# A change to a kernel

A Trainium2 kernel in raw Bass. Each change is traced through the code before it is run; then its result is given, and at the end why.

## The inputs

From the reference program:

~~~python
kernel_name = 'mk_flamingo_gated_d2_seqx_r4_f86d08'
~~~

The reference program's inputs, by name, type and shape:

~~~text
x: float32 [16, 100, 256]
ctx_768: float32 [16, 361, 192]
g_xattn: float32 [2]
g_ffn: float32 [2]
L0_xattn_Wq: float32 [256, 256]
L0_xattn_bq: float32 [256]
L0_xattn_Wk: float32 [192, 256]
L0_xattn_bk: float32 [256]
L0_xattn_Wv: float32 [192, 256]
L0_xattn_bv: float32 [256]
L0_xattn_W1: float32 [256, 512]
L0_xattn_b1: float32 [512]
L0_xattn_W2: float32 [512, 256]
L0_xattn_b2: float32 [256]
L0_ffn_Wq: float32 [256, 512]
L0_ffn_bq: float32 [512]
L0_ffn_bn_gamma: float32 [64]
L0_ffn_bn_beta: float32 [64]
L0_ffn_sub_key0: float32 [32, 32]
L0_ffn_sub_key1: float32 [32, 32]
L0_ffn_expert_down: float32 [256, 256]
L0_ffn_expert_up: float32 [256, 256]
L1_xattn_Wq: float32 [256, 512]
L1_xattn_Wk: float32 [192, 512]
L1_xattn_Wv: float32 [192, 512]
L1_xattn_Wo: float32 [512, 256]
L1_xattn_bo: float32 [256]
L1_ffn_w1: float32 [8, 256, 1024]
L1_ffn_w2: float32 [8, 1024, 256]
~~~

## The kernel

This version passes the check below. Parts that the changes do not touch are left out, as marked.

~~~python
from contextlib import ExitStack
import concourse.bass as bass
from concourse import mybir
F32 = mybir.dt.float32
BF16 = mybir.dt.bfloat16
F32R = mybir.dt.float32r
ALU = mybir.AluOpType
ACT = mybir.ActivationFunctionType
AX = mybir.AxisListType
B, S, D = 16, 100, 256
M, DC = 361, 192
DT = DC - 128
# ... lines 13 to 15 left out
H1, D1 = 8, 64
HID = 512
MSTART = [0, 128, M - 128]
OVERLAP = 2 * 128 - MSTART[2]
TOP, NKEY, NEXP = 4, 32, 256
WK = B * 4
EPS = 1e-5
TINY = 1e-24
def program(nc, x, ctxT, g_xattn, g_ffn, Wq0, bq0, Wk0, bk0, Wv0, bv0, W1, b1, W2, b2, Wqf, bqf, gamma, beta,
            key0, key1, downT, up, Wq1, Wk1, Wv1, Wo1, bo1, w1T, w2, out):
    with ExitStack() as stack:
# ... lines 27 to 31 left out
        def bank(n, *dims, parts=128, dt=F32):
            size = 1
            for d in dims:
                size *= d
            ap = psum[0:parts, n, 0:size] if dt == F32 else psum[0:parts, n, :].bitcast(dt)[:, 0:size]
            if len(dims) == 1:
                return ap
            names = " ".join("abc"[:len(dims)])
            return ap.rearrange(f"p ({names}) -> p {names}", **{n: d for n, d in zip("abc", dims)})
# ... lines 41 to 48 left out
        ident = sb("ident", [128, 128]); identb = sb("identb", [128, 128], BF16)
# ... lines 50 to 59 left out
        xs = sb("xs", [S, B, D])
        hidden = sb("hidden", [S, B, NEXP])
        qall = sb("qall", [128, 4, B * S])
        qstat = sb("qstat", [128, 4, B, 6])
        prod = sb("prod", [128, 2, D])
# ... lines 65 to 67 left out
        xl = sb("xl", [S, 2, D]); xT = sb("xT", [128, 2, S]); xT2 = sb("xT2", [128, 2, S])
        mx = sb("mx", [S, H0]); parts = sb("parts", [S, 2, 96], BF16); mxb = sb("mxb", [96, 2, 8, S], BF16)
        prob = sb("prob", [128, 2, 3, 4, S])
# ... lines 71 to 82 left out
        v0 = sb1("v0", [128, 3, H0, 32])
# ... lines 84 to 101 left out
        def need(eng, s, value):
            if not isinstance(value, int) or value > 0:
                eng.wait_ge(s, value)
# ... lines 105 to 140 left out
        def load_context(eng, b, done):
            eng.dma_start(ctx[:, 0, 0:M], ctxT[b, 0:128, :]).then_inc(done, 16)
            for i in range(2):
                eng.dma_start(ctx[64 * i:64 * i + 64, 1, 0:M], ctxT[b, 128:DC, :]).then_inc(done, 16)
        wstage = qall[:].rearrange("p c n -> p (c n)")[:, 0:2 * 1536].rearrange("p (k n) -> p k n", k=2)
        with nc.Block() as block:
            @block.sync
            def _(sp):
                sp.dma_start(xs[:], x.rearrange("b s d -> s b d")).then_inc(x_loaded, 16)
# ... lines 150 to 189 left out
                def next_context(b):
                    sp.wait_ge(ctx_lo, b)
                    sp.wait_ge(ctx_mix, b)
                    load_context(sp, b, ctx_loaded)
# ... lines 194 to 209 left out
            def _(pool):
# ... lines 211 to 214 left out
                nc.gpsimd.memset(ctx[:, :, M:MP], 0.0).then_inc(padded, 1)
# ... lines 216 to 237 left out
                for i in range(2):
                    nc.gpsimd.tensor_tensor(quads[:, i, :], quads[:, i, :], quads[:, i + 2, :], ALU.add).then_inc(halves, 1)
                pool.wait_ge(halves, 2)
                nc.gpsimd.tensor_tensor(pairmask[:], quads[:, 0, :], quads[:, 1, :], ALU.add).then_inc(halves, 1)
# ... lines 242 to 247 left out
                nc.gpsimd.tensor_scalar(gb2[:], b2b[:], tgate[0:S, 0:1], None, ALU.mult).then_inc(consts_ready, 1)
                nc.gpsimd.tensor_scalar(gbo[:], bo1b[:], tgate[0:S, 1:2], None, ALU.mult).then_inc(consts_ready, 1)
                nc.gpsimd.tensor_scalar(bv0m[:], bv0b[:], lastmask[:], None, ALU.mult).then_inc(consts_ready, 1)
                pool.wait_ge(consts_ready, 6)
                def root1(b):
                    pool.wait_ge(ln1_var, b + 1)
                    nc.gpsimd.tensor_tensor(vare[:, 0, :], mv[:, 0, 1:2], eps[:], ALU.add).then_inc(ln1_eps, 1)
                    pool.wait_ge(ln1_eps, b + 1)
                    nc.gpsimd.tensor_tensor(rstd[:, 0, :], vare[:, 0, :], half[0:S, :], ALU.pow).then_inc(ln1_rstd, 1)
                def bias_residual(b):
                    pool.wait_ge(xl1_ready, b + 1)
                    nc.gpsimd.tensor_tensor(xs[:, b, :], xs[:, b, :], gb2[:], ALU.add).then_inc(biased, 1)
                def mask_queries(b):
                    bk, n = ring("q", b - 1)
                    pool.wait_ge(ring_free[bk], n + 1)
                    nc.gpsimd.tensor_tensor(
                        qm[:], qT[:].unsqueeze(2).broadcast_to([128, 2, 2, S]),
                        pairmask[:].unsqueeze(1).unsqueeze(3).broadcast_to([128, 2, 2, S]), ALU.mult).then_inc(q_masked, 1)
                    pool.wait_ge(q_hi, b + 1)
                    nc.gpsimd.tensor_tensor(qlo[:], qm[:], qhi[:].bitcast(F32), ALU.subtract).then_inc(q_lo, 1)
                def step(b, p, attn, after, more):
# ... lines 269 to 271 left out
                    if after:
                        t = b - 1
                        pool.wait_ge(ln2_var, t + 1)
                        nc.gpsimd.tensor_tensor(vare[:, 1, :], mv[:, 1, 1:2], eps[:], ALU.add).then_inc(ln2_eps, 1)
# ... lines 276 to 286 left out
            def _(act):
                act.wait_ge(loaded, NLOADED)
                nc.scalar.activation(tgate[:], gate[:], ACT.Tanh).then_inc(gates_ready, 1)
# ... lines 290 to 293 left out
                def drain_tail(name, b, dst, src, func=ACT.Copy):
# ... lines 295 to 300 left out
                def drain_xT(b):
                    bk, n = ring("xT", b - 1)
                    act.wait_ge(ring_full[bk], n + 1)
                    nc.scalar.activation(xT[:], bank(bk, 2, S), ACT.Copy).then_inc(ring_free[bk], 1)
# ... lines 305 to 307 left out
                def step(b, p, attn, after, more):
                    t = b - 1
                    if after:
                        drain_tail("oT", t, oT[:, 0:2, :], bank(7, 2, S))
# ... lines 312 to 319 left out
                    if after:
                        drain_tail("x2T", t, xT2[:], bank(7, 2, S))
# ... lines 322 to 324 left out
                    if after:
                        drain_tail("down", t, hidden[:, t, :], bank(7, NEXP, parts=S))
                    if attn:
                        for i in range(12):
                            sb_, n = stb(f"t{i}", b)
                            act.wait_ge(st_full[sb_], n + 1)
                            nc.scalar.activation(prob[:, i // 3 % 2, i % 3, :, :], bank(4 + sb_, 4, S), ACT.Exp,
                                                 scale=D0 ** -0.5).then_inc(st_free[sb_], 1)
# ... lines 333 to 335 left out
                        nc.scalar.activation(oTp[:], bank(6, 4, S), ACT.Copy).then_inc(o_free, 1)
# ... lines 337 to 343 left out
            def _(dve):
# ... lines 345 to 355 left out
                def norm(b, k, stat_sem, var_sem, rstd_sem, ready):
                    carry()
                    nc.vector.bn_stats(stat[:, k, :], xs[:, b, :]).then_inc(stat_sem, 1)
                    dve.wait_ge(stat_sem, b + 1)
                    carry()
                    nc.vector.bn_aggr(mv[:, k, :], stat[:, k, :]).then_inc(var_sem, 1)
                def norm_apply(b, k, rstd_sem, ready):
                    dve.wait_ge(rstd_sem, b + 1)
                    nc.vector.tensor_scalar(xl[:, k, :], xs[:, b, :], mv[:, k, 0:1], rstd[:, k, :], ALU.subtract,
                                            ALU.mult).then_inc(ready, 1)
                def key_remainder(b, c):
                    bk, n = ring(f"k{c}", b - 1)
                    dve.wait_ge(k_hi, 2 * b + c + 1)
                    nc.vector.scalar_tensor_tensor(klo[:, c, :], bank(bk, MP), bk0s[:, c:c + 1], khi[:, c, :].bitcast(F32),
                                                   ALU.add, ALU.subtract).then_inc(ring_free[bk], 1)
                def bias_queries(b):
                    bk, n = ring("q", b - 1)
                    dve.wait_ge(ring_full[bk], n + 1)
                    nc.vector.tensor_tensor(qT[:], bank(bk, 2, S), bq0s[:].unsqueeze(2).broadcast_to([128, 2, S]),
                                            ALU.add).then_inc(ring_free[bk], 1)
                def step(b, p, attn, after, more):
                    t = b - 1
                    def drain_values(mc):
# ... lines 379 to 381 left out
                        if mc < 2:
                            nc.vector.tensor_tensor(v0[:, mc, :, 0:D0], src, bv0b[:].rearrange("p (h d) -> p h d", h=H0),
                                                    ALU.add).then_inc(ring_free[bk], 1)
                        else:
                            nc.vector.scalar_tensor_tensor(v0[:, mc, :, 0:D0], src, lastmask[:],
                                                           bv0m[:].rearrange("p (h d) -> p h d", h=H0), ALU.mult,
                                                           ALU.add).then_inc(ring_free[bk], 1)
                    def maxima(i):
                        bk, n = ring(f"s{i}", b)
                        dve.wait_ge(ring_full[bk], n + 1)
                        nc.vector.reduce_max(mx[:, i:i + 1], bank(bk, M, parts=S), AX.X).then_inc(ring_free[bk], 1)
                    def split(c):
# ... lines 394 to 396 left out
                        nc.vector.tensor_copy(parts[:, c, 0:8], mx[:, 8 * c:8 * c + 8]).then_inc(parts_hi, 1)
# ... lines 398 to 400 left out
                    def spread(c):
                        dve.wait_ge(tail_full, tail(f"m{c}", t) + 1)
                        nc.vector.tensor_tensor(mxb[:, c, :, :],
                                                bank(7, S, parts=96, dt=BF16).unsqueeze(1).broadcast_to([96, 8, S]),
                                                partmask[:].unsqueeze(2).broadcast_to([96, 8, S]), ALU.mult).then_inc(tail_free, 1)
                    if attn:
                        drain_values(0)
                    if after:
# ... lines 409 to 412 left out
                        nc.vector.tensor_tensor(o[:, 0:D].rearrange("p (h d) -> p h d", h=H0), nat[:, :, 0:D0],
                                                rden[:].unsqueeze(2).broadcast_to([S, H0, D0]), ALU.mult).then_inc(tail_free, 1)
# ... lines 415 to 419 left out
                    if after:
                        dve.wait_ge(tail_full, tail("h", t) + 1)
                        nc.vector.tensor_tensor(h[:], bank(7, HID, parts=S), b1b[:], ALU.add).then_inc(tail_free, 1)
# ... lines 423 to 425 left out
                    if attn:
                        bk, n = ring("prod", b)
                        dve.wait_ge(ring_full[bk], n + 1)
                        if isinstance(b, int) and b == 0:
                            nc.vector.tensor_copy(prod[:], bank(bk, 2, D)).then_inc(ring_free[bk], 1)
                        else:
                            nc.vector.tensor_tensor(prod[:], bank(bk, 2, D), prod[:], ALU.add).then_inc(ring_free[bk], 1)
# ... lines 433 to 435 left out
                    if after:
                        dve.wait_ge(tail_full, tail("y", t) + 1)
                        dve.wait_ge(biased, t + 1)
                        nc.vector.scalar_tensor_tensor(xs[:, t, :], bank(7, D, parts=S), tgate[0:S, 0:1], xs[:, t, :],
                                                       ALU.mult, ALU.add).then_inc(tail_free, 1)
# ... lines 441 to 459 left out
                    if after:
                        dve.wait_ge(tail_full, tail("qf", t) + 1)
                        nc.vector.tensor_tensor(qall[:, :, bass.ts(t, S)], bank(7, 4, S), bqfs[:].unsqueeze(2).broadcast_to([128, 4, S]),
                                                ALU.add).then_inc(tail_free, 1)
# ... lines 464 to 486 left out
            def _(pe):
# ... lines 488 to 520 left out
                def step(b, p, attn, after, more):
# ... lines 522 to 524 left out
                    def scores(*heads):
                        for i in heads:
                            bk, n = ring(f"s{i}", b)
                            need(pe, ring_free[bk], n)
                            c, hd = divmod(i, 8)
                            nc.tensor.matmul(bank(bk, MP, parts=S), qstack[:, p, c, hd // 2, hd % 2, :], kstack[:, p, c, hd // 2, :],
                                             start=True, stop=True).then_inc(ring_full[bk], 1)
                    def put_parts(c):
                        open_tail(f"m{c}")
                        pe.wait_ge(parts_ready, 2 * b + c + 1)
                        nc.tensor.transpose(bank(7, S, parts=96, dt=BF16), parts[:, c, :], identb[0:S, 0:S]).then_inc(tail_full, 1)
                    def tscores(i):
                        g, mc = divmod(i, 3)
                        c = g // 2
                        hs = slice(4 * (g % 2), 4 * (g % 2) + 4)
                        if mc == 0 and g % 2 == 0:
                            pe.wait_ge(tail_free, tail(f"m{c}", t) + 1)
                        k, n = stb(f"t{i}", b)
                        need(pe, st_free[k], n)
                        dst = bank(4 + k, 4 * S)
                        nc.tensor.matmul(dst, negones[:], mxb[:, c, hs, :].rearrange("p h s -> p (h s)"), start=True, stop=False)
                        for a in range(2):
                            q = 2 * (g % 2) + a
                            last = nc.tensor.matmul(dst[:, 2 * S * a:2 * S * a + 2 * S], kstack[:, p, c, q, chunk[mc]],
                                                    qstack[:, p, c, q, :, :].rearrange("p a s -> p (a s)"), start=False, stop=a == 1)
                        last.then_inc(st_full[k], 1)
                    def values(i):
                        g, mc = divmod(i, 3)
# ... lines 553 to 561 left out
                    def values_of(mc):
                        project(f"v{mc}", b, lambda k: bank(k, D), [(cparts[:, x, chunk[mc]], wctx[:, w, VAL0]) for w, x in PASSES])
# ... lines 564 to 626 left out
                    if after:
                        open_tail("qf")
                        for mo in range(4):
                            for k in range(2):
                                last = nc.tensor.matmul(bank(7, 4, S)[:, mo, :], wqf[:, k, 128 * mo:128 * mo + 128], xT2[:, k, :],
                                                        start=k == 0, stop=k == 1)
                        last.then_inc(tail_full, 1)
                    if attn:
                        scores(10, 11)
                    if more:
                        transpose_x(b + 1)
                    if after:
                        open_tail("down")
                        for k in range(2):
                            last = nc.tensor.matmul(bank(7, NEXP, parts=S), xT2[:, k, :], downs[:, k, :], start=k == 0, stop=k == 1)
                        last.then_inc(tail_full, 1)
                    if attn:
                        scores(12)
                    if more:
                        queries(b + 1)
                    if attn:
                        put_parts(0)
                        scores(13, 14, 15)
                        for mc in range(3):
                            bk, n = ring(f"v{mc}", b)
                            pe.wait_ge(ring_free[bk], n + 1)
                        for i in range(12):
                            if i == 4:
                                put_parts(1)
                            tscores(i)
# ... lines 657 to 670 left out
        ups = sb("ups", [128, 2, D]); wq1 = sb("wq1", [128, 2, HID]); wo1 = sb("wo1", [128, 4, D])
# ... lines 672 to 675 left out
        with nc.Block() as block:
            @block.sync
            def _(sp):
                for w, src in ((ups, up), (wq1, Wq1), (wo1, Wo1)):
# ... lines 680 to 682 left out
            def _(act):
                nc.scalar.activation(hidden[:], hidden[:], ACT.Gelu).then_inc(gelu_done, 1)
                act.wait_ge(gelu_done, 1)
            @block.tensor
            def _(pe):
# ... lines 688 to 692 left out
                nc.tensor.transpose(bank(2, 128), keyd[:], ident[:]).then_inc(keyT_full, 1)
            @block.gpsimd
            def _(pool):
# ... lines 696 to 698 left out
                nc.gpsimd.tensor_scalar(varq[:], varq[:], EPS, None, ALU.add).then_inc(rstdq_eps, 1)
# ... lines 700 to 702 left out
            def _(dve):
# ... lines 704 to 712 left out
                then(nc.vector.reduce_sum(mean[:], bank(0, 4), AX.X))
                then(nc.vector.tensor_scalar(dev[:], agg[:, :, 0], mean[:], None, ALU.subtract))
                then(nc.vector.tensor_tensor(dev[:], dev[:], dev[:], ALU.mult))
                then(nc.vector.tensor_tensor(spreads[:], dev[:], agg[:, :, 1], ALU.add))
                then(nc.vector.tensor_tensor(keysq[:], keys[:], keys[:], ALU.mult))
                then(nc.vector.reduce_sum(keyn[:], keysq[:], AX.X))
                nc.vector.tensor_scalar(keyn[:], keyn[:], TINY, None, ALU.max).then_inc(keyn_ready, 1)
                then(nc.vector.memset(keyd[:], 0.0))
                dve.wait_ge(spread_summed, 1)
                nc.vector.reduce_sum(varq[:], bank(1, 4), AX.X).then_inc(varq_ready, 1)
                dve.wait_ge(keyr_ready, 1)
                for i in range(4):
                    q = slice(32 * i, 32 * i + 32)
                    nc.vector.tensor_scalar(keyd[q, q], keys[q, :], keyr[q, :], None, ALU.mult).then_inc(keyd_ready, 1)
                dve.wait_ge(rstdq_ready, 1)
                then(nc.vector.tensor_tensor(qscale[:], rstdq[:], gam[:], ALU.mult))
                then(nc.vector.tensor_tensor(mean[:], mean[:], qscale[:], ALU.mult))
# ... lines 730 to 732 left out
        kT1 = sb("kT1", [128, 4, M]); v1 = sb("v1", [128, 3, H1, D1 + 1]); qz1 = sb("qz1", [128, 4, 2, S])
        rden1 = sb("rden1", [S, H1])
        qn = sb("qn", [128, 4, S]); qsq = sb("qsq", [128, 4, S]); n2s = sb("n2s", [S, 16]); rn = sb("rn", [S, 16])
# ... lines 736 to 738 left out
        prb = sb("prb", [S, 8, 2, NKEY]); outer = sb("outer", [S, 8, NEXP]); wt = sb("wt", [S, NEXP]); beyond = sb("beyond", [S, 1])
        gw = sb("gw", [S, NEXP]); gT = sb("gT", [128, 2, S])
        ctx3_loaded = sem("ctx3_loaded"); ctx3_hi = sem("ctx3_hi"); ctx3_lo = sem("ctx3_lo"); ctx3_mix = sem("ctx3_mix")
        masks_ready = sem("masks_ready"); v1_ones = sem("v1_ones"); stored = sem("stored")
        a_full = [sem(f"a_full{i}") for i in range(2)]
        a_free = [sem(f"a_free{i}") for i in range(2)]
        t_full = [sem(f"t_full{i}") for i in range(2)]
        t_free = [sem(f"t_free{i}") for i in range(2)]
        pv_full = [sem(f"pv_full{i}") for i in range(2)]
        pv_free = [sem(f"pv_free{i}") for i in range(2)]
        f_full = sem("f_full"); f_free = sem("f_free"); r_full = sem("r_full"); r_free = sem("r_free")
        ln3_stat = sem("ln3_stat"); ln3_var = sem("ln3_var"); ln3_eps = sem("ln3_eps"); ln3_rstd = sem("ln3_rstd"); xl3_ready = sem("xl3_ready")
        ln4_stat = sem("ln4_stat"); ln4_var = sem("ln4_var"); ln4_eps = sem("ln4_eps"); ln4_rstd = sem("ln4_rstd"); xl4_ready = sem("xl4_ready")
        hi3 = sem("parts_hi3"); parts3 = sem("parts_ready3"); biased3 = sem("biased3"); rden1_ready = sem("rden1_ready")
        qn_ready = sem("qn_ready"); qsq_ready = sem("qsq_ready"); rn_ready = sem("rn_ready"); expo_ready = sem("expo_ready")
# ... lines 754 to 771 stand in the diff
            step(0, True, False, True, True)
            with eng.Fori(1, B - 2) as b:
                step(b, True, True, True, True)
            step(B - 2, True, True, True, False)
            step(B - 1, True, True, False, False)
            step(B, False, True, False, False)
        with nc.Block() as block:
            @block.sync
            def _(sp):
                def store(t):
# ... lines 782 to 792 stand in the diff
            def _(pool):
                nc.gpsimd.memset(score[:], FILL).then_inc(masks_ready, 1)
                nc.gpsimd.memset(v1[:], 1.0).then_inc(v1_ones, 1)
                pool.wait_ge(v1_ones, 1)
                nc.gpsimd.affine_select(out=v1[:, 2, :, :].rearrange("p h d -> p (h d)"), in_=v1[:, 2, :, :].rearrange("p h d -> p (h d)"),
                                        compare_op=ALU.is_ge, fill=0.0, base=-OVERLAP, pattern=[[0, H1 * (D1 + 1)]],
                                        channel_multiplier=1).then_inc(masks_ready, 1)
                def root(b, k, var, eps_added, ready):
                    pool.wait_ge(var, b + 1)
                    nc.gpsimd.tensor_tensor(vare[:, k, :], mv[:, k, 1:2], eps[:], ALU.add).then_inc(eps_added, 1)
                    pool.wait_ge(eps_added, b + 1)
# ... lines 804 to 817 stand in the diff
                        root(m, 0, ln3_var, ln3_eps, ln3_rstd)
                    if mix:
                        split_lo(pool, b + 1, ctx3_hi, ctx3_lo)
                    if choose:
                        pool.wait_ge(outer_ready, f + 1)
                        nc.gpsimd.tensor_tensor(outer[:, 0:4, :], outer[:, 0:4, :], outer[:, 4:8, :], ALU.add).then_inc(halved, 1)
                        pool.wait_ge(halved, 2 * f + 1)
                        nc.gpsimd.tensor_tensor(outer[:, 0:2, :], outer[:, 0:2, :], outer[:, 2:4, :], ALU.add).then_inc(halved, 1)
                        pool.wait_ge(halved, 2 * f + 2)
                        nc.gpsimd.tensor_tensor(wt[:], outer[:, 0, :], outer[:, 1, :], ALU.add).then_inc(wt_ready, 1)
                steps(pool, step)
            @block.scalar
            def _(act):
                def drain(name, b, dst, src, func=ACT.Copy, **kw):
                    k, n = a3(name, b)
                    act.wait_ge(a_full[k], n + 1)
                    nc.scalar.activation(dst, src(k), func, **kw).then_inc(a_free[k], 1)
                def step(b, attn, after, mix, choose):
                    t, m, f = b - 1, b + 1, b + 2
                    if choose:
# ... lines 838 to 878 stand in the diff
                def carry():
                    nc.vector.memset(scratch[:], 0.0)
                dve.wait_ge(masks_ready, 2)
                def norm(b, k, stat_sem, var_sem):
                    carry()
                    nc.vector.bn_stats(stat[:, k, :], xs[:, b, :]).then_inc(stat_sem, 1)
                    dve.wait_ge(stat_sem, b + 1)
                    carry()
                    nc.vector.bn_aggr(mv[:, k, :], stat[:, k, :]).then_inc(var_sem, 1)
                def norm_apply(b, k, rstd_sem, ready):
                    dve.wait_ge(rstd_sem, b + 1)
                    nc.vector.tensor_scalar(xl[:, k, :], xs[:, b, :], mv[:, k, 0:1], rstd[:, k, :], ALU.subtract,
                                            ALU.mult).then_inc(ready, 1)
                def step(b, attn, after, mix, choose):
                    t, m, f = b - 1, b + 1, b + 2
                    if after:
                        for i in range(2):
                            dve.wait_ge(pv_full[i], t + 1)
                            src = bank(4 + i, 4, D1 + 1, parts=S)
                            nc.vector.reciprocal(rden1[:, 4 * i:4 * i + 4], src[:, :, D1]).then_inc(rden1_ready, 1)
                            dve.wait_ge(rden1_ready, 2 * t + i + 1)
                            nc.vector.tensor_tensor(o[:, D * i:D * i + D].rearrange("p (h d) -> p h d", h=4), src[:, :, 0:D1],
                                                    rden1[:, 4 * i:4 * i + 4].unsqueeze(2).broadcast_to([S, 4, D1]),
                                                    ALU.mult).then_inc(pv_free[i], 1)
                    if attn:
                        k, n = a3("q", b)
                        dve.wait_ge(a_full[k], n + 1)
# ... lines 906 to 911 stand in the diff
                        nc.vector.scalar_tensor_tensor(xs[:, t, :], bank(7, D, parts=S), tgate[0:S, 1:2], xs[:, t, :], ALU.mult,
# ... lines 913 to 944 stand in the diff
                        split_mix(dve, b + 1, ctx3_hi, ctx3_mix)
                    if choose:
                        dve.wait_ge(f_full, f3("sc", b) + 1)
                        dve.wait_ge(rn_ready, f + 1)
                        nc.vector.tensor_tensor(score[:, :, 0:NKEY], bank(6, 16, NKEY, parts=S), rn[:].unsqueeze(2).broadcast_to([S, 16, NKEY]),
                                                ALU.mult).then_inc(f_free, 1)
                        dve.wait_ge(f_free, f3("sc", b) + 1)
# ... lines 952 to 962 left out
                        nc.vector.scalar_tensor_tensor(kept[:], marked[:, :, 0:NKEY], TAKEN / 2, expo[:], ALU.is_ge,
                                                       ALU.mult).then_inc(kept_ready, 1)
                        dve.wait_ge(kept_ready, f + 1)
                        nc.vector.reduce_sum(den[:], kept[:], AX.X).then_inc(den_ready, 1)
                        dve.wait_ge(den_ready, f + 1)
                        nc.vector.reciprocal(rdn[:], den[:]).then_inc(rdn_ready, 1)
                        dve.wait_ge(rdn_ready, f + 1)
                        nc.vector.tensor_tensor(prb[:].rearrange("p h s k -> p (h s) k"), kept[:], rdn[:].unsqueeze(2).broadcast_to([S, 16, NKEY]),
                                                ALU.mult).then_inc(prb_ready, 1)
                        dve.wait_ge(prb_ready, f + 1)
                        nc.vector.tensor_tensor(outer[:].rearrange("p h (i j) -> p h i j", i=8),
# ... lines 974 to 986 stand in the diff
                def step(b, attn, after, mix, choose):
                    t, m, f = b - 1, b + 1, b + 2
                    def project(name, dst, pairs):
                        k, n = a3(name, b)
                        need(pe, a_free[k], n)
                        for j in range(len(pairs)):
                            last = nc.tensor.matmul(dst(k), pairs[j][0], pairs[j][1], start=j == 0, stop=j == len(pairs) - 1)
                        last.then_inc(a_full[k], 1)
                    def keys_of(c):
# ... lines 996 to 1004 stand in the diff
                                             stop=False)
                            for c in range(2):
                                last = nc.tensor.matmul(dst[:, 2 * S * c:2 * S * c + 2 * S], kT1[:, 2 * g + c, chunk[mc]],
                                                        qz1[:, 2 * g + c, :, :].rearrange("p h s -> p (h s)"), start=False, stop=c == 1)
                            last.then_inc(t_full[i % 2], 1)
                    def attend(g):
                        need(pe, pv_free[g], b)
                        for i in (3 * g + 1, 3 * g + 2):
                            pe.wait_ge(t_free[i % 2], 3 * b + i // 2 + 1)
                        for j in range(4):
                            for mc in range(3):
# ... lines 1016 to 1025 stand in the diff
                            pe.wait_ge(pv_free[i], t + 1)
                        for k in range(4):
# ... lines 1028 to 1069 stand in the diff
                        for c in range(4):
                            last = nc.tensor.matmul(bank(6, 4, 4, parts=S)[:, c, :], qsq[:, c, :], ones4[:], start=True, stop=True)
                        last.then_inc(f_full, 1)
                    if mix:
                        need(pe, f_free, f3("gT", b))
                        pe.wait_ge(gw_ready, m + 1)
                        for k in range(2):
# ... lines 1077 to 1109 stand in the diff
_INS = ["x", "ctxT", "g_xattn", "g_ffn", "L0_xattn_Wq", "L0_xattn_bq", "L0_xattn_Wk", "L0_xattn_bk", "L0_xattn_Wv", "L0_xattn_bv",
        "L0_xattn_W1", "L0_xattn_b1", "L0_xattn_W2", "L0_xattn_b2", "L0_ffn_Wq", "L0_ffn_bq", "L0_ffn_bn_gamma", "L0_ffn_bn_beta",
        "L0_ffn_sub_key0", "L0_ffn_sub_key1", "downT", "L0_ffn_expert_up", "L1_xattn_Wq", "L1_xattn_Wk", "L1_xattn_Wv",
        "L1_xattn_Wo", "L1_xattn_bo", "w1T", "w2"]
def kernel(**inputs):
    import numpy as _np
# ... lines 1116 to 1123 left out
    laid["w1T"] = laid["L1_ffn_w1"].transpose(0, 2, 1).reshape(B, 128, 4, D)
    laid["w2"] = laid["L1_ffn_w2"].reshape(B, 128, 4, D)
# ... lines 1126 to 1131 left out
    args.append(nc.dram_tensor("out_0", (B, S, D), _mybir.dt.float32, kind="ExternalOutput").ap())
# ... lines 1133 to 1135 left out
~~~

## The check

Each version is built for the chip and then run in the instruction-level simulator with its race detector on. The run must end, and the outputs must be finite and agree with the reference within bounds. A version can fail by a data race, a semaphore race, a deadlock, NaN or inf, wrong values, a read of memory that it has not written, or a refusal by the build. The simulator fills memory that was never written with NaN and refuses most reads of bytes that still belong to an earlier tile. The race detector takes semaphore waits and drains, with what follows from them, as order. Queue order serves between TensorE's matmuls and transposes, except in the row-tile case below; on another engine it does not order a compute instruction's write after an earlier compute instruction's read, whatever the distance. It also counts as data races, when nothing orders them, two engines on one PSUM bank and 32-partition quadrant, reads included; two matmuls from different row tiles of one tiling mode into one bank and quadrant; and two Pool instructions in which different Q7 cores both read or both write the same 16 partitions, the cores being counted from each operand's start partition. A wait on an engine's compute instruction covers its earlier compute instructions. Most reads of SBUF or PSUM bytes last written under another tensor's name are refused, padding included.

## Change 1, to the kernel above

~~~diff
--- before.py
+++ after.py
@@ -754,18 +754,18 @@
         top_ready = sem("top_ready"); floor_set = sem("floor_set"); marked_ready = sem("marked_ready"); kept_ready = sem("kept_ready")
         den_ready = sem("den_ready"); rdn_ready = sem("rdn_ready"); prb_ready = sem("prb_ready"); outer_ready = sem("outer_ready")
         halved = sem("halved"); wt_ready = sem("wt_ready"); beyond_ready = sem("beyond_ready"); wt_whole = sem("wt_whole"); gw_ready = sem("gw_ready")
-        A3 = {n: i for i, n in enumerate(["k0", "k1", "q", "k2", "k3", "v0", "v1"] + [f"s{i}" for i in range(H1)] + ["v2"])}
-        R3 = {n: i for i, n in enumerate(["m", "oT", "y", "x4T", "out"])}
+        A3 = {n: i for i, n in enumerate(["k0", "k1", "q", "k2", "k3", "v0", "v1", "v2"] + [f"s{i}" for i in range(H1)])}
+        R3 = ["oT", "y", "x4T", "out", "m"]
+        F3 = ["n2", "gT", "y2", "sc", "x3T"]
         def a3(name, b):
             return A3[name] % 2, b * (len(A3) // 2) + A3[name] // 2
         def f3(name, b):
             if not isinstance(b, int):
-                return 6 + 5 * b + ["x3T", "n2", "gT", "sc", "y2"].index(name)
-            uses = [(s, n) for s in range(-2, B) for n, on in
-                    (("x3T", s >= 0), ("n2", s < B - 2), ("gT", -1 <= s < B - 1), ("sc", s < B - 2), ("y2", -1 <= s < B - 1)) if on]
+                return 7 + 5 * b + F3.index(name)
+            uses = [(s, n) for s in range(-2, B) for n in F3 if (s < B - 2 if n in ("n2", "sc") else -1 <= s < B - 1)]
             return uses.index((b, name))
-        def r3(name, b):
-            return b * len(R3) + R3[name]
+        def r3(name, t):
+            return 1 + t * len(R3) + R3.index(name)
         def steps(eng, step):
             step(-2, False, False, False, True)
             step(-1, False, False, True, True)
@@ -782,11 +782,15 @@
                     sp.wait_ge(r_free, r3("out", t) + 1)
                     sp.dma_start(out[t], xs[:, t, :]).then_inc(stored, 16)
                 load_context(sp, 0, ctx3_loaded)
-                with sp.Fori(1, B) as b:
+                def next_context(b):
                     sp.wait_ge(ctx3_lo, b)
                     sp.wait_ge(ctx3_mix, b)
                     load_context(sp, b, ctx3_loaded)
+                next_context(1)
+                with sp.Fori(1, B - 1) as b:
+                    next_context(b + 1)
                     store(b - 1)
+                store(B - 2)
                 store(B - 1)
                 sp.wait_ge(stored, 16 * B)
             @block.gpsimd
@@ -804,14 +808,15 @@
                     nc.gpsimd.tensor_tensor(rstd[:, k, :], vare[:, k, :], half[0:S, :], ALU.pow).then_inc(ready, 1)
                 def step(b, attn, after, mix, choose):
                     t, m, f = b - 1, b + 1, b + 2
-                    if attn:
-                        pool.wait_ge(xl3_ready, b + 1)
-                        nc.gpsimd.tensor_tensor(xs[:, b, :], xs[:, b, :], gbo[:], ALU.add).then_inc(biased3, 1)
-                    if after:
-                        root(t, 1, ln4_var, ln4_eps, ln4_rstd)
                     if choose:
                         pool.wait_ge(qn_ready, f + 1)
                         nc.gpsimd.tensor_tensor(qsq[:], qn[:], qn[:], ALU.mult).then_inc(qsq_ready, 1)
+                    if attn:
+                        pool.wait_ge(xl3_ready, b + 1)
+                        nc.gpsimd.tensor_tensor(xs[:, b, :], xs[:, b, :], gbo[:], ALU.add).then_inc(biased3, 1)
+                    if after:
+                        root(t, 1, ln4_var, ln4_eps, ln4_rstd)
+                    if choose:
                         pool.wait_ge(f_free, f3("n2", b) + 1)
                         nc.gpsimd.tensor_tensor(rn[:], n2s[:], half[0:S, :].broadcast_to([S, 16]), ALU.pow).then_inc(rn_ready, 1)
                     if mix:
@@ -838,41 +843,44 @@
                         nc.scalar.activation(qn[:], qall[:, :, bass.ts(f, S)], ACT.Identity, scale=qscale[:],
                                              bias=qshift[:]).then_inc(qn_ready, 1)
                     if attn:
-                        drain("k0", b, kT1[:, 0, :], lambda k: bank(k, M))
+                        for c in range(2):
+                            drain(f"k{c}", b, kT1[:, c, :], lambda k: bank(k, M))
                     if after:
                         act.wait_ge(r_full, r3("oT", t) + 1)
                         nc.scalar.activation(oT[:], bank(7, 4, S), ACT.Copy).then_inc(r_free, 1)
                     if attn:
-                        act.wait_ge(f_full, f3("x3T", b) + 1)
-                        nc.scalar.activation(xT[:], bank(6, 2, S), ACT.Copy).then_inc(f_free, 1)
-                        for c in range(1, 4):
+                        for c in range(2, 4):
                             drain(f"k{c}", b, kT1[:, c, :], lambda k: bank(k, M))
-                    if after:
-                        act.wait_ge(r_full, r3("x4T", t) + 1)
-                        nc.scalar.activation(xT2[:], bank(7, 2, S), ACT.Copy).then_inc(r_free, 1)
-                    if attn:
                         act.wait_ge(masks_ready, 2)
                         for mc in range(2):
                             drain(f"v{mc}", b, v1[:, mc, :, 0:D1], lambda k: bank(k, H1, D1), ACT.Identity)
                     if mix:
                         act.wait_ge(f_full, f3("gT", b) + 1)
                         nc.scalar.activation(gT[:], bank(6, 2, S), ACT.Copy).then_inc(f_free, 1)
-                    def probabilities(g):
-                        for mc in range(3):
-                            i = 3 * g + mc
-                            act.wait_ge(t_full[i % 2], 3 * b + i // 2 + 1)
-                            nc.scalar.activation(prob[:, g, mc, :, :], bank(2 + i % 2, 4, S), ACT.Exp,
-                                                 scale=D1 ** -0.5).then_inc(t_free[i % 2], 1)
                     if attn:
                         drain("v2", b, v1[:, 2, :, 0:D1], lambda k: bank(k, H1, D1), ACT.Identity, scale=lastmask[:])
-                        probabilities(0)
                     if mix:
                         split_hi(act, b + 1, ctx3_loaded, ctx3_hi)
+                    if after:
+                        act.wait_ge(r_full, r3("x4T", t) + 1)
+                        nc.scalar.activation(xT2[:], bank(7, 2, S), ACT.Copy).then_inc(r_free, 1)
+                    def probabilities(*chunks):
+                        for i in chunks:
+                            act.wait_ge(t_full[i % 2], 3 * b + i // 2 + 1)
+                            nc.scalar.activation(prob[:, i // 3, i % 3, :, :], bank(2 + i % 2, 4, S), ACT.Exp,
+                                                 scale=D1 ** -0.5).then_inc(t_free[i % 2], 1)
+                    if attn:
+                        probabilities(0, 1)
+                    if mix:
+                        act.wait_ge(f_full, f3("x3T", b) + 1)
+                        nc.scalar.activation(xT[:], bank(6, 2, S), ACT.Copy).then_inc(f_free, 1)
+                    if attn:
+                        probabilities(2)
                     if choose:
                         act.wait_ge(f_free, f3("sc", b) + 1)
                         nc.scalar.activation(expo[:], score[:, :, 0:NKEY], ACT.Exp).then_inc(expo_ready, 1)
                     if attn:
-                        probabilities(1)
+                        probabilities(3, 4, 5)
                 steps(act, step)
             @block.vector
             def _(dve):
@@ -906,6 +914,12 @@
                         nc.vector.tensor_tensor(qz1[:], bank(k, 4, S).unsqueeze(2).broadcast_to([128, 4, 2, S]),
                                                 headmask1[:].unsqueeze(1).unsqueeze(3).broadcast_to([128, 4, 2, S]),
                                                 ALU.mult).then_inc(a_free[k], 1)
+                    if mix:
+                        dve.wait_ge(beyond_ready, m + 1)
+                        dve.wait_ge(wt_ready, m + 1)
+                        nc.vector.tensor_tensor(wt[:, NEXP - 1:NEXP], wt[:, NEXP - 1:NEXP], beyond[:], ALU.add).then_inc(wt_whole, 1)
+                        dve.wait_ge(wt_whole, m + 1)
+                        nc.vector.tensor_tensor(gw[:], wt[:], hidden[:, m, :], ALU.mult).then_inc(gw_ready, 1)
                     if after:
                         dve.wait_ge(r_full, r3("y", t) + 1)
                         dve.wait_ge(biased3, t + 1)
@@ -913,32 +927,41 @@
                                                        ALU.add).then_inc(r_free, 1)
                         dve.wait_ge(r_free, r3("y", t) + 1)
                         norm(t, 1, ln4_stat, ln4_var)
+                    if choose:
+                        dve.wait_ge(f_full, f3("n2", b) + 1)
+                        nc.vector.tensor_scalar(n2s[:], bank(6, 16, parts=S), TINY, None, ALU.max).then_inc(f_free, 1)
+                    if after:
                         norm_apply(t, 1, ln4_rstd, xl4_ready)
+                    def maxima(*heads):
+                        for i in heads:
+                            k, n = a3(f"s{i}", b)
+                            dve.wait_ge(a_full[k], n + 1)
+                            nc.vector.reduce_max(mx[:, i:i + 1], bank(k, M, parts=S), AX.X).then_inc(a_free[k], 1)
+                    if attn:
+                        maxima(0, 1)
+                    if mix:
+                        dve.wait_ge(f_full, f3("y2", b) + 1)
+                        nc.vector.scalar_tensor_tensor(xs[:, m, :], bank(6, D, parts=S), tgate[0:S, 2:3], xs[:, m, :], ALU.mult,
+                                                       ALU.add).then_inc(f_free, 1)
+                        dve.wait_ge(f_free, f3("y2", b) + 1)
+                        norm(m, 0, ln3_stat, ln3_var)
+                    if attn:
+                        maxima(2, 3)
+                    if mix:
+                        norm_apply(m, 0, ln3_rstd, xl3_ready)
+                    if after:
                         dve.wait_ge(r_full, r3("out", t) + 1)
                         nc.vector.scalar_tensor_tensor(xs[:, t, :], bank(7, D, parts=S), tgate[0:S, 3:4], xs[:, t, :], ALU.mult,
                                                        ALU.add).then_inc(r_free, 1)
-                    if mix:
-                        dve.wait_ge(beyond_ready, m + 1)
-                        dve.wait_ge(wt_ready, m + 1)
-                        nc.vector.tensor_tensor(wt[:, NEXP - 1:NEXP], wt[:, NEXP - 1:NEXP], beyond[:], ALU.add).then_inc(wt_whole, 1)
-                        dve.wait_ge(wt_whole, m + 1)
-                        nc.vector.tensor_tensor(gw[:], wt[:], hidden[:, m, :], ALU.mult).then_inc(gw_ready, 1)
-                    if choose:
-                        dve.wait_ge(f_full, f3("n2", b) + 1)
-                        nc.vector.tensor_scalar(n2s[:], bank(6, 16, parts=S), TINY, None, ALU.max).then_inc(f_free, 1)
-                    if attn:
-                        for i in range(H1):
-                            k, n = a3(f"s{i}", b)
-                            dve.wait_ge(a_full[k], n + 1)
-                            nc.vector.reduce_max(mx[:, i:i + 1], bank(k, M, parts=S), AX.X).then_inc(a_free[k], 1)
+                    if attn:
+                        maxima(4, 5, 6, 7)
                         for i in (H1 - 2, H1 - 1):
                             k, n = a3(f"s{i}", b)
                             dve.wait_ge(a_free[k], n + 1)
                         nc.vector.tensor_copy(parts[:, 0, 0:8], mx[:, 0:8]).then_inc(hi3, 1)
                         dve.wait_ge(hi3, b + 1)
                         nc.vector.tensor_tensor(parts[:, 0, 32:40], mx[:, 0:8], parts[:, 0, 0:8], ALU.subtract).then_inc(parts3, 1)
-                    if attn:
-                        dve.wait_ge(r_full, r3("m", b) + 1)
+                        dve.wait_ge(r_full, r3("m", t) + 1)
                         nc.vector.tensor_tensor(mxb[:, 0, :, :], bank(7, S, parts=96, dt=BF16).unsqueeze(1).broadcast_to([96, 8, S]),
                                                 partmask[:].unsqueeze(2).broadcast_to([96, 8, S]), ALU.mult).then_inc(r_free, 1)
                     if mix:
@@ -974,13 +997,6 @@
                                                 prb[:, :, 0, 0:8].unsqueeze(3).broadcast_to([S, 8, 8, NKEY]),
                                                 prb[:, :, 1, :].unsqueeze(2).broadcast_to([S, 8, 8, NKEY]), ALU.mult).then_inc(outer_ready, 1)
                         nc.vector.reduce_sum(beyond[:], prb[:, :, 0, 8:NKEY], AX.XY).then_inc(beyond_ready, 1)
-                    if mix:
-                        dve.wait_ge(f_full, f3("y2", b) + 1)
-                        nc.vector.scalar_tensor_tensor(xs[:, m, :], bank(6, D, parts=S), tgate[0:S, 2:3], xs[:, m, :], ALU.mult,
-                                                       ALU.add).then_inc(f_free, 1)
-                        dve.wait_ge(f_free, f3("y2", b) + 1)
-                        norm(m, 0, ln3_stat, ln3_var)
-                        norm_apply(m, 0, ln3_rstd, xl3_ready)
                 steps(dve, step)
             @block.tensor
             def _(pe):
@@ -996,9 +1012,9 @@
                         project(f"k{c}", lambda k: bank(k, MP), [(wctx[:, w, KEY1.start + 128 * c:KEY1.start + 128 * c + 128], cparts[:, x, :]) for w, x in PASSES])
                     def values_of(mc):
                         project(f"v{mc}", lambda k: bank(k, HID), [(cparts[:, x, chunk[mc]], wctx[:, w, VAL1]) for w, x in PASSES])
-                    def probabilities(g):
-                        for mc in range(3):
-                            i = 3 * g + mc
+                    def tscores(*chunks):
+                        for i in chunks:
+                            g, mc = divmod(i, 3)
                             need(pe, t_free[i % 2], 3 * b + i // 2)
                             dst = bank(2 + i % 2, 4 * S)
                             nc.tensor.matmul(dst, negones[:], mxb[:, 0, 4 * g:4 * g + 4, :].rearrange("p h s -> p (h s)"), start=True,
@@ -1016,10 +1032,17 @@
                                 last = nc.tensor.matmul(bank(4 + g, 4, D1 + 1, parts=S)[:, j, :], prob[:, g, mc, j, :],
                                                         v1[:, mc, 4 * g + j, :], start=mc == 0, stop=mc == 2)
                         last.then_inc(pv_full[g], 1)
+                    def scores(*heads):
+                        for i in heads:
+                            k, n = a3(f"s{i}", b)
+                            need(pe, a_free[k], n)
+                            nc.tensor.matmul(bank(k, M, parts=S), qz1[:, i // 2, i % 2, :], kT1[:, i // 2, :], start=True,
+                                             stop=True).then_inc(a_full[k], 1)
                     if attn:
                         pe.wait_ge(ctx3_lo, b + 1)
                         pe.wait_ge(ctx3_mix, b + 1)
                         keys_of(0)
+                        keys_of(1)
                     if after:
                         need(pe, r_free, r3("oT", t))
                         for i in range(2):
@@ -1028,42 +1051,24 @@
                             last = nc.tensor.transpose(bank(7, 4, S)[:, k, :], o[:, 128 * k:128 * k + 128], ident[0:S, 0:S])
                         last.then_inc(r_full, 1)
                     if attn:
-                        pe.wait_ge(xl3_ready, b + 1)
-                        need(pe, f_free, f3("x3T", b))
-                        for k in range(2):
-                            last = nc.tensor.transpose(bank(6, 2, S)[:, k, :], xl[:, 0, 128 * k:128 * k + 128], ident[0:S, 0:S])
-                        last.then_inc(f_full, 1)
-                        keys_of(1)
                         k, n = a3("q", b)
                         need(pe, a_free[k], n)
-                        pe.wait_ge(f_free, f3("x3T", b) + 1)
+                        pe.wait_ge(f_free, f3("x3T", b - 1) + 1)
                         for mo in range(4):
                             for j in range(2):
                                 last = nc.tensor.matmul(bank(k, 4, S)[:, mo, :], wq1[:, j, 128 * mo:128 * mo + 128], xT[:, j, :],
                                                         start=j == 0, stop=j == 1)
                         last.then_inc(a_full[k], 1)
+                        keys_of(2)
+                        keys_of(3)
                     if after:
                         need(pe, r_free, r3("y", t))
                         for k in range(4):
                             last = nc.tensor.matmul(bank(7, D, parts=S), oT[:, k, :], wo1[:, k, :], start=k == 0, stop=k == 3)
                         last.then_inc(r_full, 1)
                     if attn:
-                        keys_of(2)
-                        keys_of(3)
-                    if after:
-                        need(pe, r_free, r3("x4T", t))
-                        pe.wait_ge(xl4_ready, t + 1)
-                        for k in range(2):
-                            last = nc.tensor.transpose(bank(7, 2, S)[:, k, :], xl[:, 1, 128 * k:128 * k + 128], ident[0:S, 0:S])
-                        last.then_inc(r_full, 1)
-                    if attn:
                         values_of(0)
                         values_of(1)
-                    if after:
-                        need(pe, r_free, r3("out", t))
-                        for k in range(2):
-                            last = nc.tensor.matmul(bank(7, D, parts=S), xT2[:, k, :], prod[:, k, :], start=k == 0, stop=k == 1)
-                        last.then_inc(r_full, 1)
                     if choose:
                         need(pe, f_free, f3("n2", b))
                         pe.wait_ge(qsq_ready, f + 1)
@@ -1077,33 +1082,51 @@
                             last = nc.tensor.transpose(bank(6, 2, S)[:, k, :], gw[:, 128 * k:128 * k + 128], ident[0:S, 0:S])
                         last.then_inc(f_full, 1)
                     if attn:
-                        k, n = a3("k3", b)
-                        pe.wait_ge(a_free[k], n + 1)
-                        for i in range(H1):
-                            k, n = a3(f"s{i}", b)
-                            need(pe, a_free[k], n)
-                            nc.tensor.matmul(bank(k, M, parts=S), qz1[:, i // 2, i % 2, :], kT1[:, i // 2, :], start=True,
-                                             stop=True).then_inc(a_full[k], 1)
+                        values_of(2)
+                    if after:
+                        need(pe, r_free, r3("x4T", t))
+                        pe.wait_ge(xl4_ready, t + 1)
+                        for k in range(2):
+                            last = nc.tensor.transpose(bank(7, 2, S)[:, k, :], xl[:, 1, 128 * k:128 * k + 128], ident[0:S, 0:S])
+                        last.then_inc(r_full, 1)
+                    if attn:
+                        for name in ("v0", "v1"):
+                            k, n = a3(name, b)
+                            pe.wait_ge(a_free[k], n + 1)
+                        scores(0, 1)
+                    if mix:
+                        need(pe, f_free, f3("y2", b))
+                        for k in range(2):
+                            last = nc.tensor.matmul(bank(6, D, parts=S), gT[:, k, :], ups[:, k, :], start=k == 0, stop=k == 1)
+                        last.then_inc(f_full, 1)
+                    if attn:
+                        scores(2, 3)
+                    if after:
+                        need(pe, r_free, r3("out", t))
+                        for k in range(2):
+                            last = nc.tensor.matmul(bank(7, D, parts=S), xT2[:, k, :], prod[:, k, :], start=k == 0, stop=k == 1)
+                        last.then_inc(r_full, 1)
+                    if attn:
+                        scores(4, 5, 6, 7)
                     if choose:
                         need(pe, f_free, f3("sc", b))
                         for c in range(4):
                             last = nc.tensor.matmul(bank(6, 4, 128, parts=S)[:, c, :], qn[:, c, :], keyT[:], start=True, stop=True)
                         last.then_inc(f_full, 1)
                     if attn:
-                        need(pe, r_free, r3("m", b))
+                        need(pe, r_free, r3("m", t))
                         pe.wait_ge(parts3, b + 1)
                         nc.tensor.transpose(bank(7, S, parts=96, dt=BF16), parts[:, 0, :], identb[0:S, 0:S]).then_inc(r_full, 1)
-                        values_of(2)
-                    if attn:
-                        pe.wait_ge(r_free, r3("m", b) + 1)
-                        probabilities(0)
+                        pe.wait_ge(r_free, r3("m", t) + 1)
+                        tscores(0, 1)
                     if mix:
-                        need(pe, f_free, f3("y2", b))
+                        pe.wait_ge(xl3_ready, m + 1)
+                        need(pe, f_free, f3("x3T", b))
                         for k in range(2):
-                            last = nc.tensor.matmul(bank(6, D, parts=S), gT[:, k, :], ups[:, k, :], start=k == 0, stop=k == 1)
+                            last = nc.tensor.transpose(bank(6, 2, S)[:, k, :], xl[:, 0, 128 * k:128 * k + 128], ident[0:S, 0:S])
                         last.then_inc(f_full, 1)
                     if attn:
-                        probabilities(1)
+                        tscores(2, 3, 4, 5)
                         attend(0)
                         attend(1)
                 steps(pe, step)
~~~

### Trace

1. The diff, hunk by hunk.
 - Tables: `A3` puts v2 before s0..s7. `R3` becomes a list with "m" last, and `r3` takes t. `F3` is reordered and its base becomes 7.
 - SP: one context is prefetched ahead of the stores.
 - Pool: `qsq` moves to the front of the step.
 - ACT: k0 and k1 drain together, x4T is later, x3T sits among the exponentials, and `probabilities` takes chunks.
 - DVE: gw goes before y, n2 before `norm_apply(t)`, y2 and ln3 go between maxima, and the tail block is removed.
 - PE: the same reordering on banks 0/1 (a), 2/3 (t), 6 (f) and 7 (r). x3T now transposes row m for the next step.

2. Ring a. The positions are k0 0, k1 1, q 2, k2 3, k3 4, v0 5, v1 6, v2 7, s0 8 .. s7 15. PE issues k0, k1, q, k2, k3, v0, v1, v2, s0..s7, the same order. Sixteen names give 8 uses per bank per step. s0 waits `a_free[0]` >= 8b+4 (k0, q, k3, v1) and s1 waits `a_free[1]` >= 8b+4 (k1, k2, v0, v2).
 The old wait on k3 is gone, so do the scores read a finished `kT1` and `qz1`? The loop over "v0", "v1" plus s0's own need cover ACT through v1, which it drains after k3, and DVE's q use. Closed by the count 8b+4.

3. Ring f, bank 6. PE order in a step is n2, gT, y2, sc, x3T, which is `F3`. Step -2 has n2 0, sc 1. Step -1 has n2 2, gT 3, y2 4, sc 5, x3T 6. Step 0 starts at 7, so `7 + 5 * b` holds. For b = B-2 = 14 only gT, y2, x3T run, at 77, 78, 79, because the filter drops n2 and sc there. Step 13's x3T is 7+65+4 = 76, so the list agrees with the formula. `f3("x3T", b - 1)` is 6 at b = 0 and 79 at b = 15. Both drainers (DVE for n2, y2, sc; ACT for gT, x3T) increment `f_free`, but each PE use needs every earlier one freed, so the increments are totally ordered.

4. Ring r, bank 7. m at step b is 1 + 5(b-1) + 4 = 5b, thus 0 at b = 0. Step 1 has oT 1, y 2, x4T 3, out 4, m 5. Step 16 has oT 76 .. out 79. PE issues oT, y, x4T, out, m. At b = 0 the need is 0 and is skipped. `store(t)` waits 5t+5, the free of out at t+1's step (5 for t = 0). Exact.

5. SP. Contexts 0 and 1, then the loop b = 1..14 loads 2..15 and stores 0..13, then 14 and 15. `next_context(b + 1)` waits for the splits of context b, made in step b-1; step b needs context b+1 only at `split_hi`. The load precedes the store that waits on step b. No cycle.

6. Could the new order deadlock a middle step? PE n2 waits `qsq_ready`; Pool's qsq follows its own outer sums of step b-1, which need DVE's choose part of b-1. That part needs sc and `expo`; ACT reaches expo after P0, P1, x3T, P2. x3T on PE needs `xl3_ready` (DVE, earlier) and sc freed, which DVE does before it waits for expo. PE t2 comes after x3T and needs P0's free. That chain ends.
 gT needs gw, which needs `wt_ready` m+1, Pool's sums of step b-1, and DVE does gw before y. x4T needs `norm_apply(t)`, which needs n2's drain and Pool's `root(t)`; n2 is already issued by PE. Pool's `biased3` waits `xl3_ready` b+1, produced in the previous step.
 y2 needs gT freed by ACT, which comes after v1's drain. DVE's maxima 0,1 / y2 / 2,3 / out / 4..7 match PE's s0,s1 / y2 / s2,s3 / out / s4..7. ln3's `root(m)` on Pool follows rn, which needs n2 freed. No circular wait.
 Step -1: PE n2, gT, y2, sc, x3T; DVE gw, n2, y2, norm, apply, split, sc. It ends as well.

7. Write after read.
 - `qn` at step b: is PE's sc(b-1) done? ACT passed `act.wait_ge(f_free, f3("sc", b) + 1)` in the earlier step, and n2, and with it qsq's read, precedes sc. TensorE matmuls complete in program order, as the Trainium skill's TensorE page states.
 - `xT`: ACT writes it after x3T(b) on PE, which follows q(b). The next q waits for x3T's free.
 - `cparts`: `split_hi` follows the v2 drain; v2 is the last of PE's projections in the step.
 - `gw`: the previous gT read precedes y2(b-1), whose full DVE waited on.
 - `beyond`: its reader is waited through `wt_whole` before the next write.
 - `outer`: DVE rewrites it after the `wt_ready` wait, which covers Pool's reads.

8. DVE itself: out overwrites `xs[:, t, :]`, which `norm_apply(t)` reads on the same queue. Is anything beyond queue order there? `xl4_ready` gates x4T, x4T's free gates out, and DVE waits for out's full. Covered.
 `stat`/`mv` slot 0: bn_aggr of the previous row is covered through the rstd wait, and the apply's read of mv through `xl3_ready`, x3T on PE and the later q full. Slot 1 goes the same way through x4T.
 `mx` rewritten by the early `maxima(0, 1)`: parts' reads end in `parts3`, which PE awaits before m, and DVE awaited m's full.

9. `prob`, `v1` and `kT1` overwrites by ACT each wait a full semaphore from PE issued after attend(b-1). attend's t_free waits are 3b+1 and 3b+2 for g = 0 and 3b+3 twice for g = 1, matching chunk order 0..5. x3T between chunks touches bank 6 only, while the exponentials hold 2 and 3.
 `xs[:, m, :]`: y2 writes, `f_free` is awaited, norm reads, and Pool adds `gbo` only after `xl3_ready`, next step.

10. Operands and shapes are those of the moved lines, and no buffer grows. Pool gets no PSUM operand. `split_lo`, `split_mix` and `keyT` bodies are left out, but their place relative to v2 and m keeps the needed waits.

11. The riskiest new access is ACT's overwrite of `xT` for row m within step b. It is closed by the wait on x3T's full, which follows q(b) on PE, and by q's wait on `f3("x3T", b - 1) + 1`. All three ring numberings match issue order at the first, middle and last trips. The forecast is a pass.

Verdict before the run: it passes the check (chance of passing: 88 in 100).

### Result

The version passed the check.

## Why change 1 passed

A near version deadlocked:

~~~text
DeadlockException: Deadlock detected!
simulate(): machine quiescent with 18 timeline(s) still parked — deadlock:
  Core 0: ACT waits for SP, SP waits for ACT.
  The program has branches, so an instruction said to be still to come may never run.
  Core 0: ACT is stuck at I-2827 (Activation, kernel.py:132): ctx3_loaded (Sem167) is 96 and must be >= 144. SP I-2558 (DMACopy, kernel.py:142) adds 16 on each pass of its loop, and SP is stuck in that loop at I-4299; 2 more instructions would add to it.
  Core 0: SP is stuck at I-4299 (FusedRegOps, just before kernel.py:783): r_free (Sem189) is 3 and must be >= 5. ACT I-2796 (Activation, kernel.py:846) adds 1 on 
~~~

From that version to this one:

~~~diff
--- before.py
+++ after.py
@@ -783,9 +783,13 @@
                     sp.dma_start(out[t], xs[:, t, :]).then_inc(stored, 16)
                 load_context(sp, 0, ctx3_loaded)
-                with sp.Fori(1, B) as b:
+                def next_context(b):
                     sp.wait_ge(ctx3_lo, b)
                     sp.wait_ge(ctx3_mix, b)
                     load_context(sp, b, ctx3_loaded)
+                next_context(1)
+                with sp.Fori(1, B - 1) as b:
+                    next_context(b + 1)
                     store(b - 1)
+                store(B - 2)
                 store(B - 1)
                 sp.wait_ge(stored, 16 * B)
~~~

The easiest place to break was the sync queue. ACT now runs `split_hi(act, b + 1, ctx3_loaded, ctx3_hi)` before its x4T copy, whose free gates PE's out matmul and so `store(b - 1)`. Within step b, the out of row b-1 therefore depends on context b+1 being loaded.

The near version loaded context b and then stored row b-1 in the same trip, so context 2 was queued behind `store(0)`. Its message fits. `ctx3_loaded` is 96, two contexts of 3 × 16, and ACT needs 144, the third. `r_free` is 3 (m of row 0, then oT and y) and SP needs `r3("out", 0) + 1` = 5. The missing uses are x4T, behind the stuck ACT instruction, and out.

`next_context(1)` with `next_context(b + 1)` ahead of `store(b - 1)` breaks the cycle. Context b+1 then waits for the splits of context b, made in step b-1, and in the queue for `store(b - 2)`, whose out also falls in step b-1. The rule comes from the code, in-order waits on each queue; the message confirms the cycle. In the kernel before the change ACT copied x4T before `split_hi`, so the out of row 0 did not need context 2. The chip was not run.

The trace in hindsight. The forecast was right. Step 5 decided it: "The load precedes the store that waits on step b" is the order that the near version lacked, and its trips (1 to 14, loading 2 to 15, storing 0 to 13) recount correctly. Step 6 followed x4T through `norm_apply(t)` but did not list `split_hi` ahead of the ACT copy, and step 11 ranked the `xT` overwrite above the SP cycle. The ring counts in steps 2 to 4 and the t_free counts in step 9 recount correctly. Step 7 on `cparts` and step 10 rest partly on the left-out split bodies; the result settles those doubts for the simulator only.

To carry over. When a drain moves behind a wait for the next loaded buffer, follow the loading queue: check that no store ahead of that load waits on a result that needs the moved drain.
